# Semaphore accounting of the run-selection (pick) pipeline in layer 0's scan of the GNN kernel

A Trainium2 kernel in raw Bass, reviewed for correctness before it was run.

## The reference

~~~python
import numpy as np
import jax
import jax.numpy as jnp
def _softmax(x, axis=-1):
    return jax.nn.softmax(x, axis=axis)
def _gelu(x):
    return jax.nn.gelu(x, approximate=True)
def _silu(x):
    return jax.nn.silu(x)
def _sigmoid(x):
    return jax.nn.sigmoid(x)
def _layernorm(x, axis=-1, eps=1e-05):
    m = jnp.mean(x, axis=axis, keepdims=True)
    v = jnp.var(x, axis=axis, keepdims=True)
    return (x - m) / jnp.sqrt(v + eps)
def _scatter_add(tgt, idx, src, axis=0):
    return tgt.at[idx].add(src)
def _segment_sum(src, seg, n):
    return jax.ops.segment_sum(src, seg, n)
kernel_name = 'mk_gnn_preln_d1_gnn_r16_14283c'
def setup_inputs(seed: int=0):
    np.random.seed(seed)
    _w = jnp.asarray
    def _rec_inputs():
        import jax
        import jax.numpy as jnp
        _gk = jax.random.key(seed)
        x = -0.000202 + 1 * jax.random.normal(jax.random.fold_in(_gk, 1), (6250, 128), jnp.float32)
        src = jax.random.randint(jax.random.fold_in(_gk, 2), (200000,), 0, 6250, jnp.int32)
        dst = jnp.minimum((6250 * jax.random.uniform(jax.random.fold_in(_gk, 3), (200000,)) ** 2.0).astype(jnp.int32), 99999)
        _o = jnp.argsort(dst, stable=True)
        src = src[_o]
        dst = dst[_o]
        return (x, src, dst)
    x, src, dst = _rec_inputs()
    def _L0_gnn_setup():
        import jax, jax.numpy as jnp
        import numpy as np
        N = 3125
        E = 50000
        DIN = 128
        H = 256
        DOUT = 128
        NEG_SLOPE = 0.01
        def _lin(key, din, dout):
            return jax.random.normal(key, (din, dout), jnp.float32) * (1.0 / np.sqrt(din))
        def _sage_conv(x, src, dst, Wl, bl, Wr):
            agg = jax.ops.segment_max(x[src], dst, num_segments=x.shape[0])
            agg = jnp.where(jnp.isfinite(agg), agg, 0.0)
            return agg @ Wl + bl + x @ Wr
        key = jax.random.key(seed)
        ks = jax.random.split(key, 10)
        return {'x': jax.random.normal(ks[0], (N, DIN), jnp.float32), 'edge_index': jax.random.randint(ks[1], (2, E), 0, N, dtype=jnp.int64), 'Wl1': _lin(ks[2], DIN, H), 'bl1': jnp.zeros((H,), jnp.float32), 'Wr1': _lin(ks[3], DIN, H), 'Wl2': _lin(ks[4], H, H), 'bl2': jnp.zeros((H,), jnp.float32), 'Wr2': _lin(ks[5], H, H), 'Wl3': _lin(ks[6], H, DOUT), 'bl3': jnp.zeros((DOUT,), jnp.float32), 'Wr3': _lin(ks[7], H, DOUT)}
    _L0_gnn_all = _L0_gnn_setup()
    _L0_gnn_in = {k: v for k, v in _L0_gnn_all.items() if k in ('Wl1', 'bl1', 'Wr1', 'Wl2', 'bl2', 'Wr2', 'Wl3', 'bl3', 'Wr3')}
    del _L0_gnn_all
    return {'x': x, 'src': src, 'dst': dst, 'L0_gnn_Wl1': _L0_gnn_in['Wl1'], 'L0_gnn_bl1': _L0_gnn_in['bl1'], 'L0_gnn_Wr1': _L0_gnn_in['Wr1'], 'L0_gnn_Wl2': _L0_gnn_in['Wl2'], 'L0_gnn_bl2': _L0_gnn_in['bl2'], 'L0_gnn_Wr2': _L0_gnn_in['Wr2'], 'L0_gnn_Wl3': _L0_gnn_in['Wl3'], 'L0_gnn_bl3': _L0_gnn_in['bl3'], 'L0_gnn_Wr3': _L0_gnn_in['Wr3']}
def reference(x, src, dst, L0_gnn_Wl1, L0_gnn_bl1, L0_gnn_Wr1, L0_gnn_Wl2, L0_gnn_bl2, L0_gnn_Wr2, L0_gnn_Wl3, L0_gnn_bl3, L0_gnn_Wr3):
    import jax
    import jax.numpy as jnp
    def _L0_gnn_ref(x, edge_index, Wl1, bl1, Wr1, Wl2, bl2, Wr2, Wl3, bl3, Wr3):
        import jax, jax.numpy as jnp
        import numpy as np
        N = 3125
        E = 50000
        DIN = 128
        H = 256
        DOUT = 128
        NEG_SLOPE = 0.01
        def _lin(key, din, dout):
            return jax.random.normal(key, (din, dout), jnp.float32) * (1.0 / np.sqrt(din))
        def _sage_conv(x, src, dst, Wl, bl, Wr):
            agg = jax.ops.segment_max(x[src], dst, num_segments=x.shape[0])
            agg = jnp.where(jnp.isfinite(agg), agg, 0.0)
            return agg @ Wl + bl + x @ Wr
        src, dst = (edge_index[0], edge_index[1])
        h = jax.nn.leaky_relu(_sage_conv(x, src, dst, Wl1, bl1, Wr1), NEG_SLOPE)
        h = jax.nn.leaky_relu(_sage_conv(h, src, dst, Wl2, bl2, Wr2), NEG_SLOPE)
        h = jax.nn.leaky_relu(_sage_conv(h, src, dst, Wl3, bl3, Wr3), NEG_SLOPE)
        return h
    edge_index = jnp.stack([src, dst])
    h = jnp.maximum(_layernorm(x, axis=-1), 0.0)
    x = x + _L0_gnn_ref(h, edge_index, L0_gnn_Wl1, L0_gnn_bl1, L0_gnn_Wr1, L0_gnn_Wl2, L0_gnn_bl2, L0_gnn_Wr2, L0_gnn_Wl3, L0_gnn_bl3, L0_gnn_Wr3)
    return x
_drawn_inputs = setup_inputs
def setup_inputs(seed=0):
    import zlib
    import numpy as np
    out = dict(_drawn_inputs(seed))
    spreads = {'L0_gnn_bl1': (0.0, 0.27), 'L0_gnn_bl2': (0.0, 0.1), 'L0_gnn_bl3': (0.0, 0.285)}
    factors = {}
    for name, (base, spread) in spreads.items():
        noise = np.random.default_rng([zlib.crc32(name.encode()), seed]).standard_normal(out[name].shape)
        drawn = base * np.exp(spread * noise) if base else spread * noise
        out[name] = jnp.asarray(drawn.astype(out[name].dtype))
    for name, factor in factors.items():
        out[name] = (out[name] * factor).astype(out[name].dtype)
    return out
~~~

## The kernel before

This version deadlocked:

~~~text
DeadlockException: Deadlock detected!
simulate(): machine quiescent with 5 timeline(s) still parked — deadlock:
  core 0 I-418: parked on SemWait { wait: SyncWait { sync_type: semaphore, id: 130, ant_name: Some("block_scanned"), wait_mode: sem_ge_reg, wait_value: None, wait_reg: Some("Pool_tmp_414") }, receive_overhead_ns: 8 }
  core 0 I-5397: parked on SemWait { wait: SyncWait { sync_type: semaphore, id: 142, ant_name: Some("selected"), wait_mode: sem_ge_reg, wait_value: None, wait_reg: Some("Activation_tmp_5394") }, receive_overhead_ns: 4 }
  core 0 I-6333: parked on SemWait { wait: SyncWait { sync_type: semaphore, id: 141, ant_name: Some("pick_ready"), wait_mode: sem_ge_reg, wait_value: None, wait_reg: Some("DVE_tmp_2492") }, receive_overhead_ns: 11 }
  core 0 I-6367: parked on SemWait { wait: SyncWait { sync_type: semaphore, id: 141, ant_name: Some("pick_ready"), wait_mode: sem_ge_reg, wait_value: None, wait_reg: Some("PE_tmp_4260") }, receive_overhead_ns: 12 }
  core 0 I-6405: parked on SemWait { wait: SyncWait { sync_type: semaphore, id: 130, ant_name: Some("block_scanned"), wait_mode: sem_ge_reg, wait_value: None, wait_reg: Some("SP_tmp_5881") }, receive_overhead_ns: 0 }
  Core 0: DVE waits for an instruction of its own.
  The program has branches, so an instruction said to be still to come may never run.
[cut]
~~~

Parts that the change does not touch are left out, as marked.

~~~python
from contextlib import ExitStack
import concourse.bass as bass
from concourse import mybir
ALU = mybir.AluOpType
ACT = mybir.ActivationFunctionType
AXIS = mybir.AxisListType
F32 = mybir.dt.float32
BF16 = mybir.dt.bfloat16
I32 = mybir.dt.int32
U32 = mybir.dt.uint32
P = 128
BLOCKS = 7
BLOCK_COLS = 8
RING_COLS = BLOCKS * BLOCK_COLS
CHAINS = 4
RUNS = CHAINS * P
BANK = 512
GROUPS = RING_COLS // CHAINS
BLOCK_GROUPS = BLOCK_COLS // CHAINS
TURNS = 2 * GROUPS + 1
TAIL_TILES = 10
STORES = 5
ACT_TILES = 8
DMA = 16
LOWEST = -3.4028234663852886e38
TOP_EXPONENT = 0x7F000000
SLOPE = 0.01
EPS = 1e-5
NO_NODE = 1 << 20
TILE_MASK = 0x7FFFFF80
def gnn_program(nc, x, src, dst, weights, out):
    NODES, F_IN = x.shape
    RUN = src.shape[1]
    COLS = CHAINS * RUN
    TILES = NODES // P
    STEPS = -(-COLS // RING_COLS)
    LAST = COLS - (STEPS - 1) * RING_COLS
    TAIL_STEPS = TILES // TAIL_TILES
    PAIRS = TILES // 2
# ... lines 40 to 42 left out
    F_MAX = max(max(s) for s in shapes)
    KC_MAX = F_MAX // P
    NO_EDGES = P * COLS
    PATCHED = NO_EDGES + 1
    LOG_ROWS = PATCHED + RUNS
    SIGNED = STEPS * BLOCKS + 1
# ... lines 49 to 54 left out
    LANDED = [DMA * ((STEPS - 1) * BLOCK_COLS + width(b, True)) for b in range(BLOCKS)]
    LOGGED = [DMA * (STEPS - 1 + (width(b, True) > 0)) for b in range(BLOCKS)]
    tables = [nc.dram_tensor(f"features_{l}", (NODES, s[0]), F32).ap() for l, s in enumerate(shapes)]
    widths = sorted({s[0] for s in shapes})
    logs = {w: nc.dram_tensor(f"running_max_log_{w}", (LOG_ROWS, w), F32).ap() for w in widths}
    with ExitStack() as ctx:
        def sb(name, shape, dt=F32):
            return ctx.enter_context(nc.sbuf_tensor(name, shape, dt))
        def ps(name, shape, dt=F32):
            return ctx.enter_context(nc.psum_tensor(name, shape, dt))
        def sem(name):
            return ctx.enter_context(nc.semaphore(name))
# ... lines 67 to 81 left out
        PICK = CHAINS * 2 * P
# ... lines 83 to 160 left out
        logged = [sem(f"logged{b}") for b in range(BLOCKS)]
        pick_lower, pick_upper, pick_ready = sem("pick_lower"), sem("pick_upper"), sem("pick_ready")
        selected, upto_counted, below_counted = sem("selected"), sem("upto_counted"), sem("below_counted")
        run_kept = sem("run_kept")
# ... lines 165 to 180 left out
        BINS = NODES + 1
        SLOTS = BINS + P
        next_row = nc.dram_tensor("sort_next_row", (SLOTS, 1), F32).ap()
        sorted_src = nc.dram_tensor("sorted_src", (P * COLS, 1), I32).ap()
        sorted_dst = nc.dram_tensor("sorted_dst", (P * COLS, 1), I32).ap()
# ... lines 186 to 200 left out
        LAYERS = len(shapes)
        LOADS = 2 + 2 * CHAINS
        CONSTS = 15 + 2 * CHAINS
        PREP = 20 + 2 * CHAINS
        ENDS = 11
        N_WEIGHTS = 3 * LAYERS * DMA
        PER_OUT = PAIRS // STORES * DMA
# ... lines 208 to 221 left out
        def _(pool):
# ... lines 223 to 225 left out
            def sort_group(g, place):
# ... lines 227 to 236 left out
                pool.wait_ge(sort_keyed, n + 1)
                pool.sem_inc(sort_open, 1)
                pool.indirect_dma_start(s_f[:, 1:2], None, next_row,
                                        bass.IndirectOffsetOnAxis(ap=s_int[:, 2:3].bitcast(U32), axis=0)
                                        ).then_inc(sort_fetched, DMA)
                pool.wait_ge(sort_placed, n + 1)
                pool.sem_inc(sort_open, 1)
                pool.indirect_dma_start(next_row,
                                        bass.IndirectOffsetOnAxis(ap=s_int[:, 3:4].bitcast(U32), axis=0),
# ... lines 246 to 250 left out
                pool.wait_ge(sort_put[0], n * DMA + DMA)
                pool.sem_inc(sort_open, 1)
            pool.wait_ge(unsorted_known, 1)
            with pool.If(pool.value_load(unsorted[0:1, 0:1], min_val=0, max_val=1 << 24)):
# ... lines 255 to 278 left out
            for l, (w, _n) in enumerate(shapes):
# ... lines 280 to 284 left out
                def gather(i, first, last):
                    for b in used_blocks(last):
                        pool.wait_ge(block_scanned, i * BLOCKS + (SIGNED * l + b + 1))
                        if not first:
                            pool.wait_ge(logged[b], i * DMA + LOGGED[b] * l)
                        pool.sem_inc(gathers_open, 1)
                        for u in range(width(b, last)):
                            c = b * BLOCK_COLS + u
# ... lines 293 to 312 left out
                pool.wait_ge(ends_step, ENDS)
                pool.sem_inc(ends_open, 1)
                for t in range(TILES):
                    pool.indirect_dma_start(
# ... lines 317 to 320 left out
        def _(dve):
# ... lines 322 to 327 left out
            else:
                dve.sem_inc(const_done, 1)
            dve.memset(incoming[:, :, :], LOWEST).then_inc(const_done, 1)
            dve.memset(empty_row[:, :], LOWEST).then_inc(const_done, 1)
# ... lines 332 to 383 left out
            def sort_group(g, place):
# ... lines 385 to 394 left out
                dve.scalar_tensor_tensor(out=s_prior, in0=lane[:, 0:P], scalar=part[:, 0:1], in1=s_equal,
                                         op0=ALU.is_lt, op1=ALU.mult).then_inc(sort_v, 1)
                dve.tensor_reduce(s_f[:, 3:4], s_equal, AXIS.X, ALU.add).then_inc(sort_v, 1)
                dve.wait_ge(sort_v, n * done + 5)
                dve.tensor_reduce(s_f[:, 2:3], s_prior, AXIS.X, ALU.add).then_inc(sort_w, 1)
                dve.wait_ge(sort_w, n * 4 + 1)
                dve.wait_ge(sort_fetched, n * DMA + DMA)
                dve.tensor_tensor(s_f[:, 4:5], s_f[:, 1:2], s_f[:, 3:4], ALU.add).then_inc(sort_w, 1)
                dve.tensor_tensor(s_int[:, 4:5], s_f[:, 1:2], s_f[:, 2:3], ALU.add).then_inc(sort_w, 1)
                dve.scalar_tensor_tensor(out=s_f[:, 5:6], in0=s_f[:, 2:3], scalar=1.0, in1=s_f[:, 3:4],
                                         op0=ALU.add, op1=ALU.is_equal).then_inc(sort_w, 1)
                dve.wait_ge(sort_w, n * 4 + 4)
                dve.tensor_scalar(s_f[:, 6:7], part[:, 0:1], float(BINS), None, ALU.add).then_inc(sort_x, 1)
                dve.wait_ge(sort_x, n * 3 + 1)
                dve.tensor_tensor(s_f[:, 7:8], s_f[:, 0:1], s_f[:, 6:7], ALU.subtract).then_inc(sort_x, 1)
                dve.wait_ge(sort_x, n * 3 + 2)
                dve.tensor_tensor(s_f[:, 7:8], s_f[:, 7:8], s_f[:, 5:6], ALU.mult).then_inc(sort_x, 1)
                dve.wait_ge(sort_x, n * 3 + 3)
                dve.tensor_tensor(s_int[:, 3:4], s_f[:, 7:8], s_f[:, 6:7], ALU.add).then_inc(sort_placed, 1)
                dve.wait_ge(sort_put[0], n * DMA + DMA)
                if place:
                    dve.wait_ge(sort_put[1], g * DMA + DMA)
                    dve.wait_ge(sort_put[2], g * DMA + DMA)
                dve.sem_inc(sort_free, 1)
            dve.wait_ge(order_summed, 1)
            dve.tensor_copy(unsorted[:, :], back_ps[:, 0:1]).then_inc(unsorted_known, 1)
            dve.wait_ge(unsorted_known, 1)
            with dve.If(dve.value_load(unsorted[0:1, 0:1], min_val=0, max_val=1 << 24)):
                dve.wait_ge(h0_stored, DMA * TAIL_STEPS)
                dve.memset(bin_counts, 0.0).then_inc(sort_bins, 1)
                dve.wait_ge(sort_done, DMA)
                dve.sem_inc(sort_free, 1)
                with dve.Fori(0, COLS) as g:
                    sort_group(g, False)
                dve.wait_ge(sort_done, 2 * DMA)
                dve.memset(bin_starts[:, 0:1], 0.0).then_inc(sort_bins, 1)
                dve.tensor_tensor_scan(bin_starts[:, 1:SLOTS], bin_counts[:, 0:SLOTS - 1],
                                       bin_counts[:, 0:SLOTS - 1], 0.0, ALU.add, ALU.max
                                       ).then_inc(sort_bins, 1)
                dve.wait_ge(sort_done, 3 * DMA)
                with dve.Fori(0, COLS) as g:
                    sort_group(g, True)
                dve.wait_ge(sort_done, DMA * (3 + LOADS))
            dve.tensor_copy(src_turns, src_runs.rearrange("p (h j) -> p h j", h=CHAINS)).then_inc(prep_done, 1)
            dve.wait_ge(prep_done, 1)
            dve.tensor_copy(stage[:, 0:BLOCKS - 1, :],
                            src_t[:, 0:(BLOCKS - 1) * BLOCK_COLS].rearrange("p (b u) -> p b u", u=BLOCK_COLS)
                            ).then_inc(block_scanned, BLOCKS - 1)
            scratch = restart[:, :].bitcast(I32)
            scratch_ints = scratch.rearrange("p (h j) -> p h j", h=CHAINS)
            dve.tensor_scalar(scratch, dst_t, P - 1, None, ALU.bitwise_and).then_inc(prep_done, 1)
            dve.tensor_copy(run_start[:, :], dst_runs[:, :, 0]).then_inc(prep_done, 1)
            dve.tensor_copy(bounds[:, 0, :], dst_runs[:, :, 0]).then_inc(prep_done, 1)
            dve.tensor_copy(bounds[:, 1, :], next_first[:, :]).then_inc(prep_done, 1)
            dve.wait_ge(prep_done, 5)
            dve.tensor_copy(dst_low[:, :, 0:RUN], scratch_ints).then_inc(prep_done, 1)
            dve.tensor_copy(dst_low[:, :, RUN + 2], scratch_ints[:, :, 0]).then_inc(prep_done, 1)
            dve.memset(bounds[0:1, 0, 0:1], -1.0).then_inc(prep_done, 1)
            dve.tensor_tensor(joins[:, :], dst_runs[:, :, 0], prev_last[:, :], ALU.is_equal).then_inc(prep_done, 1)
            dve.wait_ge(prep_done, 9)
            dve.tensor_scalar(scratch, dst_t, TILE_MASK, None, ALU.bitwise_and).then_inc(prep_done, 1)
            for e in range(2):
                dve.scalar_tensor_tensor(
                    out=pick_bounds[:, e, :].rearrange("p (i h) -> p i h", h=CHAINS),
                    in0=lane[:, 0:PAIRS].unsqueeze(2).to_broadcast([P, PAIRS, CHAINS]), scalar=-2.0 * P,
                    in1=bounds[:, e, :].unsqueeze(1).to_broadcast([P, PAIRS, CHAINS]),
                    op0=ALU.mult, op1=ALU.add).then_inc(prep_done, 1)
            dve.wait_ge(prep_done, 12)
            dve.tensor_copy(dst_high[:, :, 0:RUN], scratch_ints).then_inc(prep_done, 1)
            dve.tensor_copy(dst_high[:, :, RUN + 2], scratch_ints[:, :, 0]).then_inc(prep_done, 1)
            dve.wait_ge(prep_done, 14)
            for h in range(CHAINS):
                dve.tensor_scalar(scratch_runs[:, h, :], dst_runs[:, h, :], run_start[:, h:h + 1], None,
                                  ALU.is_equal).then_inc(prep_done, 1)
            dve.wait_ge(prep_done, 14 + CHAINS)
            dve.tensor_reduce(lead[:, :], scratch_runs, AXIS.X, ALU.add).then_inc(prep_done, 1)
            dve.wait_ge(prep_done, 15 + CHAINS)
            for h in range(CHAINS):
                dve.tensor_scalar(lead_row[:, h:h + 1], lead[:, h:h + 1], float(CHAINS), float(h - CHAINS),
                                  ALU.mult, ALU.add).then_inc(prep_done, 1)
            dve.scalar_tensor_tensor(out=passes[:, :], in0=lead[:, :], scalar=float(RUN),
                                     in1=joins[:, :], op0=ALU.is_equal, op1=ALU.mult).then_inc(prep_done, 1)
            dve.tensor_tensor(restart_turns[:, :, 1:RUN], dst_runs[:, :, 1:RUN], dst_runs[:, :, 0:RUN - 1],
                              ALU.not_equal).then_inc(prep_done, 1)
            dve.wait_ge(prep_done, 17 + 2 * CHAINS)
            dve.tensor_scalar(patch_row[:, :], lead_row[:, :], part[:, 1:2], None, ALU.add).then_inc(prep_done, 1)
            dve.tensor_scalar(restart_turns[:, :, 1:RUN], restart_turns[:, :, 1:RUN], LOWEST, None,
                              ALU.mult).then_inc(prep_done, 1)
            dve.memset(restart_turns[:, :, 0], LOWEST).then_inc(prep_done, 1)
            dve.wait_ge(prep_done, PREP)
            dve.tensor_copy(restart_ps, restart[:, 0:RING_COLS]).then_inc(restart_staged, 1)
            for h in range(CHAINS):
                dve.tensor_scalar(diag[:, 0, h, :], ident[:, :], joins[:, h:h + 1], None,
                                  ALU.mult).then_inc(join_diag, 1)
                dve.tensor_scalar(diag[:, 1, h, :], ident[:, :], passes[:, h:h + 1], None,
                                  ALU.mult).then_inc(join_diag, 1)
            dve.wait_ge(join_spread, 1)
            dve.tensor_scalar(join_row[:, :, :].rearrange("p a b -> p (a b)"), carry_ps[:, 0:2 * RUNS],
                              -LOWEST, LOWEST, ALU.mult, ALU.add).then_inc(join_diag, 1)
            for l, (w, n) in enumerate(shapes):
                kc = w // P
                def group(g):
                    at = g % GROUPS * CHAINS * w
                    return ring[:, at:at + CHAINS * w]
                across = [P, CHAINS, 2 * P]
                def pick_slot(i):
                    return picks[:, bass.ds(i * PICK, PICK)].rearrange("p (h v) -> p h v", h=CHAINS)
                def pick_from(i):
                    dve.tensor_tensor(pick_slot(i), lane[:, :].unsqueeze(1).to_broadcast(across),
                                      pick_bounds[:, 0, bass.ds(i * CHAINS, CHAINS)].unsqueeze(2).to_broadcast(across),
                                      ALU.is_ge).then_inc(pick_lower, 1)
                def pick_not_below(i):
                    dve.wait_ge(pick_ready, i + 1)
                    dve.tensor_tensor(not_below[:, :, :], lane[:, :].unsqueeze(1).to_broadcast(across),
                                      pick_bounds[:, 1, bass.ds(i * CHAINS, CHAINS)].unsqueeze(2).to_broadcast(across),
                                      ALU.is_ge).then_inc(pick_upper, 1)
                def pick_below(i):
                    dve.wait_ge(pick_lower, i + 1)
                    dve.wait_ge(pick_upper, i + 1)
                    dve.tensor_tensor(pick_slot(i), pick_slot(i), not_below[:, :, :],
                                      ALU.subtract).then_inc(pick_ready, 1)
                def stage_block(i, b, ahead):
                    dve.tensor_copy(stage[:, b, :],
                                    src_t[:, bass.ds((i + ahead) * RING_COLS + b * BLOCK_COLS, BLOCK_COLS)]
                                    ).then_inc(block_scanned, 1)
                def scan_step(i, last, picking):
                    groups = LAST // CHAINS if last else GROUPS
                    for g in range(groups):
                        b, k = divmod(g, BLOCK_GROUPS)
                        carried = TURNS if g == 0 else 0
                        dve.wait_ge(turn, carried + 2 * g)
                        dve.tensor_tensor(
                            sum_ps[:, 0:CHAINS * w].rearrange("p (h f) -> p h f", h=CHAINS),
                            group(g - 1).rearrange("p (h f) -> p h f", h=CHAINS),
                            restart_ps[:, g * CHAINS:(g + 1) * CHAINS].unsqueeze(2).to_broadcast([P, CHAINS, w]),
                            ALU.add).then_inc(turn, 1)
                        if g == groups - 1:
                            dve.wait_ge(turn, 2 * g + 1)
                            nxt = 0 if last else (i + 1) * RING_COLS
                            dve.tensor_copy(restart_ps, restart_all[:, bass.ds(nxt, RING_COLS)]).then_inc(turn, 1)
                        columns = CHAINS * (k + 1) if last else width(b, last)
                        if last or k == 0:
                            dve.wait_ge(landed[b], i * (DMA * BLOCK_COLS) + (LANDED[b] * l + DMA * columns))
                        dve.wait_ge(turn, carried + 2 * g + 1)
                        dve.tensor_tensor(group(g), sum_ps[:, 0:CHAINS * w], group(g), ALU.max).then_inc(turn, 1)
                        if k == 0:
                            dve.wait_ge(turn, carried + 2 * g + 1)
                            if b == 0:
                                dve.sem_inc(turn, -TURNS)
                                stage_block(i, BLOCKS - 1, 0)
                            elif last:
                                stage_block(0, b - 1, 0)
                            else:
                                stage_block(i, b - 1, 1)
                        elif picking and b == 1:
                            pick_from(i)
                        elif picking and b == 2:
                            pick_not_below(i)
                        elif picking and b == 3:
                            pick_below(i)
                    if last:
                        dve.wait_ge(turn, 2 * groups + 1)
                        dve.sem_inc(turn, -(2 * groups + 1))
                        dve.sem_inc(block_scanned, 1)
                def end_rows():
                    dve.wait_ge(below_counted, TILES + 2)
                    dve.wait_ge(run_kept, TILES)
                    of_run, of_chain, first = run_id[:, :, 0], run_id[:, :, 1], run_id[:, :, 2]
                    dve.tensor_tensor(own_edges[:, :], upto[:, :], below[:, :], ALU.subtract).then_inc(ends_step, 1)
                    dve.scalar_tensor_tensor(out=in_run[:, :], in0=of_run, scalar=float(COLS), in1=of_chain,
                                             op0=ALU.mult, op1=ALU.add).then_inc(ends_step, 1)
                    dve.scalar_tensor_tensor(out=in_patch[:, :], in0=of_run, scalar=float(CHAINS), in1=of_chain,
                                             op0=ALU.mult, op1=ALU.add).then_inc(ends_step, 1)
                    dve.tensor_tensor(leads_run[:, :], first, node[:, 0, :], ALU.is_equal).then_inc(ends_step, 1)
                    dve.wait_ge(ends_step, 4)
                    dve.scalar_tensor_tensor(out=in_run[:, :], in0=upto[:, :], scalar=CHAINS / 2, in1=in_run[:, :],
                                             op0=ALU.mult, op1=ALU.add).then_inc(ends_step, 1)
                    dve.wait_ge(ends_step, 5)
                    dve.tensor_scalar(in_run[:, :], in_run[:, :], float(COLS // 2 - CHAINS - NO_EDGES), None,
                                      ALU.add).then_inc(ends_step, 1)
                    dve.wait_ge(ends_step, 6)
                    dve.scalar_tensor_tensor(out=in_patch[:, :], in0=in_patch[:, :], scalar=float(PATCHED - NO_EDGES),
                                             in1=in_run[:, :], op0=ALU.add, op1=ALU.subtract).then_inc(ends_step, 1)
                    dve.wait_ge(ends_step, 7)
                    dve.tensor_tensor(in_patch[:, :], in_patch[:, :], leads_run[:, :], ALU.mult).then_inc(ends_step, 1)
                    dve.wait_ge(ends_step, 8)
                    dve.tensor_tensor(in_run[:, :], in_run[:, :], in_patch[:, :], ALU.add).then_inc(ends_step, 1)
                    dve.wait_ge(ends_step, 9)
                    dve.scalar_tensor_tensor(out=in_run[:, :], in0=own_edges[:, :], scalar=0.0,
                                             in1=in_run[:, :], op0=ALU.is_gt, op1=ALU.mult).then_inc(ends_step, 1)
                    dve.wait_ge(ends_step, 10)
                    dve.tensor_scalar(end_row[:, 0:TILES], in_run[:, :], float(NO_EDGES), None,
                                      ALU.add).then_inc(ends_step, 1)
                dve.wait_ge(const_done, CONSTS)
                if l == 0:
                    dve.wait_ge(restart_staged, 1)
                    dve.wait_ge(h0_stored, DMA * TAIL_STEPS)
                dve.memset(group(GROUPS - 1), 0.0).then_inc(turn, TURNS)
                if l == 0:
                    with dve.Fori(0, PAIRS) as i:
                        scan_step(i, False, True)
                    with dve.Fori(PAIRS, STEPS - 1) as i:
                        scan_step(i, False, False)
                    end_rows()
                else:
                    with dve.Fori(0, STEPS - 1) as i:
                        scan_step(i, False, False)
                scan_step(STEPS - 1, True, False)
                dve.wait_ge(carry_turned, l + 1)
                dve.wait_ge(join_diag, 2 * CHAINS + 1)
                for c in range(kc):
                    dve.tensor_tensor_scan(carry_scan[:, c, :], join_row[:, 1, :],
                                           carry_ps[:, c * RUNS:(c + 1) * RUNS], 0.0,
                                           ALU.add, ALU.max).then_inc(join_step, 1)
                for c in range(kc):
                    before = sum(s[0] for s in shapes[:l]) // P
                    dve.wait_ge(join_step, before + c + 1)
                    dve.tensor_tensor(incoming[:, c, 1:RUNS], carry_scan[:, c, 0:RUNS - 1],
                                      join_row[:, 0, 1:RUNS], ALU.add).then_inc(incoming_ready, 1)
                dve.wait_ge(incoming_turned, l + 1)
                dve.wait_ge(patch_landed, DMA * CHAINS * (l + 1))
                dve.tensor_tensor(patch[:, 0:CHAINS * w], patch[:, 0:CHAINS * w], back_ps[:, 0:CHAINS * w],
                                  ALU.max).then_inc(patched, 1)
                def mask(q):
                    b = q % 3
                    dve.wait_ge(agg_turned, PAIRS * l + q + 1)
                    dve.tensor_scalar(finite[b][:, 0:2 * w], turn_ps[b][:, 0:2 * w].bitcast(I32),
                                      TOP_EXPONENT, TOP_EXPONENT, ALU.bitwise_and, ALU.bitwise_xor
                                      ).then_inc(mask_done, 1)
                def guard(q):
                    b = q % 3
                    dve.wait_ge(mask_done, PAIRS * l + q + 1)
                    dve.wait_ge(agg_zeroed, PAIRS * l + 3 + max(0, q - 2))
                    dve.sem_inc(guard_open, 1)
                    dve.copy_predicated(agg[b][:, 0:2 * w], finite[b][:, 0:2 * w], turn_ps[b][:, 0:2 * w]
                                        ).then_inc(agg_done, 1)
                def add_own(q):
                    b = q % 3
                    dve.wait_ge(z_ready, PAIRS * l + q + 1)
                    dve.tensor_tensor(z_sum[b][:, 0:2 * n], mm_ps[b][:, 0:2 * n],
                                      own[:, q * 2 * n:(q + 1) * 2 * n], ALU.add).then_inc(sum_done, 1)
                def leaky(q):
                    b = q % 3
                    kept = PER_OUT * l + DMA * (q // STORES)
                    dve.wait_ge(sum_done, PAIRS * l + q + 1)
                    if l < LAYERS - 1:
                        if kept:
                            dve.wait_ge(h_stored[q % STORES], kept)
                        dve.scalar_tensor_tensor(out=h_out[q % STORES][:, 0:2 * n], in0=z_sum[b][:, 0:2 * n],
                                                 scalar=SLOPE, in1=z_sum[b][:, 0:2 * n],
                                                 op0=ALU.mult, op1=ALU.max).then_inc(h_done, 1)
                    else:
                        dve.scalar_tensor_tensor(out=mm_ps[b][:, 0:2 * n], in0=z_sum[b][:, 0:2 * n],
                                                 scalar=SLOPE, in1=z_sum[b][:, 0:2 * n],
                                                 op0=ALU.mult, op1=ALU.max).then_inc(leaked, 1)
                def residual(q):
                    b = q % 3
                    dve.wait_ge(leaked, q + 1)
                    dve.wait_ge(h_stored[q % STORES], PER_OUT * l + DMA * (q // STORES))
                    dve.tensor_tensor(h_out[q % STORES][:, 0:2 * n], mm_ps[b][:, 0:2 * n],
                                      own[:, TILES * n + q * 2 * n:TILES * n + (q + 1) * 2 * n],
                                      ALU.add).then_inc(h_done, 1)
                dve.wait_ge(own_done, TILES * (l + 1))
                if l == LAYERS - 1:
                    dve.wait_ge(residual_loaded, DMA)
                for q in range(PAIRS + 2):
                    if q < PAIRS:
                        mask(q)
                    if q >= 2:
                        leaky(q - 2)
                    if q < PAIRS:
                        guard(q)
                    if 1 <= q <= PAIRS:
                        add_own(q - 1)
                    if q >= 2 and l == LAYERS - 1:
                        residual(q - 2)
        @block.tensor
        def _(pe):
            pe.sem_inc(below_counted, 2)
            pe.wait_ge(order_checked, 3)
            pe.matmul(back_ps[:, 0:1], ones[:, :], disorder[:, :], start=True, stop=True).then_inc(order_summed, 1)
            pe.wait_ge(join_diag, 2 * CHAINS)
            for f in range(2):
                for h in range(CHAINS):
                    mm = pe.matmul(carry_ps[:, (f * CHAINS + h) * P:(f * CHAINS + h + 1) * P], ones[:, :],
                                   diag[:, f, h, :], start=True, stop=True)
            mm.then_inc(join_spread, 1)
            pe.wait_ge(weights_loaded, N_WEIGHTS)
            pe.wait_ge(join_diag, 2 * CHAINS + 1)
            for l, (w, n) in enumerate(shapes):
                kc = w // P
                def own_turn(j, p):
                    pe.wait_ge(in_loaded[p], j * DMA + DMA * (PAIRS * l + 1))
                    for c in range(kc):
                        turn = pe.transpose(turn_ps[0][:, c * P:(c + 1) * P],
                                            h_in[p][:, c * P:(c + 1) * P], ident[:, :])
                    turn.then_inc(in_turned, 1)
                def own_project(j, p):
                    pe.wait_ge(in_copied, j * 2 + (TILES * l + p + 1))
                    for c in range(kc):
                        pe.matmul(mm_ps[p][:, 0:n], h_turned[p][:, c, :], wr_sb[l][:, c, :],
                                  start=(c == 0), stop=False)
                    pe.matmul(mm_ps[p][:, 0:n], ones[0:1, :], b_sb[l][:, :],
                              start=False, stop=True).then_inc(own_mm, 1)
                def own_pair(j):
                    for p in range(2):
                        own_turn(j, p)
                        own_project(j, p)
                def select_run(i, p):
                    pe.wait_ge(below_counted, i * 2 + (p + 1))
                    for h in range(CHAINS):
                        chosen = picks[:, bass.ds(i * PICK + (h * 2 + p) * P, P)]
                        pe.matmul(sel_ps[p][:, 0:RUN + 3], chosen, dst_low[:, h, :], start=(h == 0), stop=False)
                        mm = pe.matmul(sel_ps[p][:, 0:RUN + 3], chosen, dst_high[:, h, :],
                                       start=False, stop=(h == CHAINS - 1))
                    mm.then_inc(selected, 1)
                with pe.Fori(0, PAIRS) as i:
                    if l == 0:
                        pe.wait_ge(pick_ready, i + 2)
                        for p in range(2):
                            select_run(i, p)
                    own_pair(i)
                if l == 0:
                    pe.wait_ge(below_counted, TILES + 2)
                pe.wait_ge(block_scanned, SIGNED * (l + 1) + BLOCKS - 1)
                for c in range(kc):
                    for h in range(CHAINS):
                        f = (LAST - CHAINS + h) * w + c * P
                        turn = pe.transpose(carry_ps[:, (c * CHAINS + h) * P:(c * CHAINS + h + 1) * P],
                                            ring[:, f:f + P], ident[:, :])
                turn.then_inc(carry_turned, 1)
                pe.wait_ge(incoming_ready, sum(s[0] for s in shapes[:l + 1]) // P)
                for c in range(kc):
                    for h in range(CHAINS):
                        turn = pe.transpose(back_ps[:, h * w + c * P:h * w + (c + 1) * P],
                                            incoming[:, c, h * P:(h + 1) * P], ident[:, :])
                turn.then_inc(incoming_turned, 1)
                def turn_pair(q):
                    b = q % 3
                    if q >= 3:
                        pe.wait_ge(agg_done, PAIRS * l + q - 2)
                    for t in range(2):
                        k = 2 * q + t
                        pe.wait_ge(end_landed[k], DMA * (l + 1))
                        for c in range(kc):
                            turn = pe.transpose(turn_ps[b][:, t * w + c * P:t * w + (c + 1) * P],
                                                ring[:, k * w + c * P:k * w + (c + 1) * P], ident[:, :])
                    turn.then_inc(agg_turned, 1)
                def project_pair(q):
                    b = q % 3
                    pe.wait_ge(agg_done, PAIRS * l + q + 1)
                    if q >= 3:
                        pe.wait_ge(h_done, PAIRS * l + q - 2)
                    for t in range(2):
                        for c in range(kc):
                            mm = pe.matmul(mm_ps[b][:, t * n:(t + 1) * n],
                                           agg[b][:, t * w + c * P:t * w + (c + 1) * P],
                                           wl_sb[l][:, c, :], start=(c == 0), stop=(c == kc - 1))
                    mm.then_inc(z_ready, 1)
                pe.wait_ge(own_done, TILES * (l + 1))
                if l == 0:
                    pe.wait_ge(ends_step, ENDS)
                turn_pair(0)
                for q in range(1, PAIRS):
                    turn_pair(q)
                    project_pair(q - 1)
                project_pair(PAIRS - 1)
        @block.scalar
        def _(act):
            def deviation(s):
                t = slice(s * TAIL_TILES, (s + 1) * TAIL_TILES)
                act.wait_ge(var_done, TAIL_TILES * (s + 1))
                nc.scalar.activation(std[:, t], mean_var[:, t, 1], ACT.Sqrt, bias=eps[:, 0:1]).then_inc(std_done, 1)
            act.wait_ge(const_done, CONSTS)
            deviation(0)
            for s in range(TAIL_STEPS):
                if s < TAIL_STEPS - 1:
                    deviation(s + 1)
                act.wait_ge(norm_ready, 2 * (s + 1))
                for k in range(s * TAIL_TILES, s * TAIL_TILES + ACT_TILES):
                    nc.scalar.activation(h0_all[:, k, :], x_all[:, k, :], ACT.Relu, bias=shift[:, k:k + 1],
                                         scale=rstd[:, k:k + 1]).then_inc(h0_done, 1)
            act.sem_inc(upto_counted, 1)
            act.wait_ge(join_diag, 2 * CHAINS + 1)
            for b in range(3):
                nc.scalar.activation(agg[b][:, :], zeros[:, :], ACT.Copy).then_inc(agg_zeroed, 1)
            for l, (w, n) in enumerate(shapes):
                if l == 0:
                    act.wait_ge(h0_stored, DMA * TAIL_STEPS)
                else:
                    for b in range(STORES):
# ... lines 786 to 879 left out
def kernel(**inputs):
# ... lines 881 to 905 left out
    given = {
        name: nc.dram_tensor(name, a.shape, mybir.dt.from_np(a.dtype), kind="ExternalInput").ap()
        for name, a in arrays.items()
    }
    out = nc.dram_tensor("out", (rows, arrays["L0_gnn_Wl3"].shape[1]), F32, kind="ExternalOutput").ap()
# ... lines 911 to 915 left out
~~~

## The change

The kernel builds, for each pair of node tiles, a 0/1 matrix that selects the run holding a node's last edge. VectorE makes it in three steps spread over one scan step, guarded by `pick_lower`, `pick_upper` and `pick_ready`, and TensorE consumes it. The previous version stopped with VectorE and TensorE parked on `pick_ready`. The change gives `pick_ready` a starting credit of one in layer 0, so that the first use of the single `not_below` buffer finds it free and the thresholds `i + 1` and `i + 2` line up with the trips.

~~~diff
--- before.py
+++ after.py
@@ -586,8 +586,9 @@
                     dve.tensor_scalar(end_row[:, 0:TILES], in_run[:, :], float(NO_EDGES), None,
                                       ALU.add).then_inc(ends_step, 1)
                 dve.wait_ge(const_done, CONSTS)
                 if l == 0:
+                    dve.sem_inc(pick_ready, 1)
                     dve.wait_ge(restart_staged, 1)
                     dve.wait_ge(h0_stored, DMA * TAIL_STEPS)
                 dve.memset(group(GROUPS - 1), 0.0).then_inc(turn, TURNS)
                 if l == 0:
~~~

## The check

The check is the build for the chip, then a run in the instruction-level simulator with its race detector on. The run must end, and the outputs must be finite and agree with the reference within bounds. The ways it can end:

A. it passes
B. a data race: two accesses to the same memory (SBUF, PSUM or DRAM) that nothing orders, a PSUM bank conflict among them
C. a semaphore race: a wait that different increments can meet, or an increment or clear that is not ordered with a wait and can change what the wait sees
D. deadlock or hang: instructions wait on each other for ever, whether the build finds the cycle, the simulator stops, or the run times out
E. NaN or inf turns up in an output or on the way
F. wrong values: finite, but they differ from the reference by more than the check allows
G. a read of memory that was never written or still holds another tile's data, or an access out of bounds
H. the build refuses the kernel: no space, an operand or instruction that the hardware rules do not allow, or a check of the builder such as low-precision accumulation
I. the chip stops the program with an error

## The review, before the run

**The old stop.** At trip 0 `pick_not_below` executes `dve.wait_ge(pick_ready, i + 1)`, which needs 1. The only increment shown was in `pick_below(0)`, later on the same queue. That explains the message that DVE waits for an instruction of its own. The other four parked waits follow from it. Pool and SP need `block_scanned`, PE needs `pick_ready`, and ACT needs `selected`, which PE increments.

**Counts on `pick_ready`.** The credit is issued once, under `if l == 0`, outside any `Fori`. `pick_below` adds 1 in each of the `PAIRS` trips.
- Before trip i's `pick_not_below` the value reaches 1 + i, and the wait is i + 1.
- After `pick_below(i)` it is i + 2, which is PE's `pe.wait_ge(pick_ready, i + 2)`.
- If the nodes are padded to 6400, PAIRS is 25. PE's last wait is then 26 and the final value is 26.
- With `BLOCK_GROUPS` = 2, the `elif` arms for b = 1, 2, 3 are taken only at k = 1, so each pick step runs once a trip, in order.

**Premature release.** The credit precedes the waits on `restart_staged` and `h0_stored`. PE's smallest threshold is 2, so the credit alone releases nothing on PE. The wait for 1 is on the DVE queue, after the credit in program order.

**Semaphore race.** Every increment of `pick_ready` in the code shown comes from the DVE queue. The credit precedes `pick_below(0)`. Each `pick_below(i)` follows a wait that needs `pick_below(i-1)` complete. No threshold can be met by another set of increments. There is no clear or decrement. Priming of this kind is already used in `pe.sem_inc(below_counted, 2)` and `act.sem_inc(upto_counted, 1)`.

**Buffers.**
- `not_below` is one buffer. Its overwrite at trip i waits until `pick_below(i-1)`, its reader, has finished. The credit leaves that guard exact instead of loosening it.
- `pick_slot(i)` is a separate slice per trip. `pick_below` waits for `pick_lower` and `pick_upper` at i + 1 before it updates the slice. PE reads it only after i + 2.
- `pick_bounds`, `dst_low` and `dst_high` are finished before `dve.wait_ge(prep_done, PREP)`. PE inherits that order through `pick_ready`.

**Downstream, reached only now.**
- `select_run(i, p)` waits for `below_counted` at 2i + p + 1 against a credit of 2, which matches two `sel_ps` buffers. The final wait, `TILES + 2`, equals the credit plus one count per tile.
- `end_rows` waits for the same total and for `run_kept` at `TILES`, after the DVE loop has issued all picks. PE and ACT can therefore drain without further help from DVE.
- `block_scanned` starts at 6, gains 7 a step, and gains 1 at the end of a layer. That is 6 + `SIGNED`·(l+1), exactly PE's `SIGNED * (l + 1) + BLOCKS - 1`.
- The range `Fori(PAIRS, STEPS - 1)` is 25 to 27 if RUN is 391 (COLS 1564, STEPS 28, LAST 52), so it is not negative. Thirteen groups in the last step still stage all seven blocks.

**PSUM.** The change touches no bank. The sharing of `sel_ps`, `carry_ps`, `turn_ps` and `back_ps` lies in omitted lines. The waits on `below_counted` before the carry transposes, and on `join_diag` before the layers, are what such sharing would need.

**Numerics.** The difference of two comparisons gives 1 for `bound0 <= v < bound1`, one run per node. Splitting dst into its low 7 bits and its multiples of 128 keeps the selection exact even in bf16. No operand or shape changes, and the previous version had already built and begun simulating.

**Least trusted place.** The omitted ACT loop that turns `selected` into `upto_counted`, `below_counted` and `run_kept` runs past its first wait only now. A miscount or bank overlap there would have been hidden by the earlier stop. The visible totals on the PE and DVE sides agree with one increment per tile, and nothing visible contradicts it.

Chances: A 0.83, B 0.04, C 0.04, D 0.04, E 0.005, F 0.025, G 0.01, H 0.005, I 0.005.

Forecast: A

## The result

The version failed with a semaphore race.

~~~text
SemaphoreRace: DVE (I-2790) waits for semaphore $122 landed0 >= 3520, which can be met by Pool (I-566) (incremented it to 3472), Pool (I-569) (incremented it to 3488), Pool (I-572) (incremented it to 3504), Pool (I-575) (incremented it to 3520) and also by Pool (I-578) (incremented it to 3536), Pool (I-581) (incremented it to 3552), Pool (I-584) (incremented it to 3568), Pool (I-587) (incremented it to 3584): on hardware the wait may pass after either.
~~~

## The repair

A later version passed the same check. Against the failing version:

~~~diff
--- before.py
+++ after.py
@@ -526,37 +526,36 @@
                         dve.tensor_tensor(
                             sum_ps[:, 0:CHAINS * w].rearrange("p (h f) -> p h f", h=CHAINS),
                             group(g - 1).rearrange("p (h f) -> p h f", h=CHAINS),
                             restart_ps[:, g * CHAINS:(g + 1) * CHAINS].unsqueeze(2).to_broadcast([P, CHAINS, w]),
                             ALU.add).then_inc(turn, 1)
                         if g == groups - 1:
                             dve.wait_ge(turn, 2 * g + 1)
                             nxt = 0 if last else (i + 1) * RING_COLS
                             dve.tensor_copy(restart_ps, restart_all[:, bass.ds(nxt, RING_COLS)]).then_inc(turn, 1)
-                        columns = CHAINS * (k + 1) if last else width(b, last)
-                        if last or k == 0:
-                            dve.wait_ge(landed[b], i * (DMA * BLOCK_COLS) + (LANDED[b] * l + DMA * columns))
-                        dve.wait_ge(turn, carried + 2 * g + 1)
-                        dve.tensor_tensor(group(g), sum_ps[:, 0:CHAINS * w], group(g), ALU.max).then_inc(turn, 1)
                         if k == 0:
                             dve.wait_ge(turn, carried + 2 * g + 1)
                             if b == 0:
-                                dve.sem_inc(turn, -TURNS)
                                 stage_block(i, BLOCKS - 1, 0)
                             elif last:
                                 stage_block(0, b - 1, 0)
                             else:
                                 stage_block(i, b - 1, 1)
-                        elif picking and b == 1:
+                            dve.wait_ge(landed[b], i * (DMA * BLOCK_COLS) + (LANDED[b] * l + DMA * width(b, last)))
+                        dve.wait_ge(turn, carried + 2 * g + 1)
+                        dve.tensor_tensor(group(g), sum_ps[:, 0:CHAINS * w], group(g), ALU.max).then_inc(turn, 1)
+                        if g == 0:
+                            dve.sem_inc(turn, -TURNS)
+                        if picking and k and b == 1:
                             pick_from(i)
-                        elif picking and b == 2:
+                        elif picking and k and b == 2:
                             pick_not_below(i)
-                        elif picking and b == 3:
+                        elif picking and k and b == 3:
                             pick_below(i)
                     if last:
                         dve.wait_ge(turn, 2 * groups + 1)
                         dve.sem_inc(turn, -(2 * groups + 1))
                         dve.sem_inc(block_scanned, 1)
                 def end_rows():
                     dve.wait_ge(below_counted, TILES + 2)
                     dve.wait_ge(run_kept, TILES)
                     of_run, of_chain, first = run_id[:, :, 0], run_id[:, :, 1], run_id[:, :, 2]
~~~

## Which parts matter

Each of these was run through the same check:

- only the part of the repair at lines 535 to 539 (from `columns = CHAINS * (k + 1) if last else width(b, last)`) of the failing version: deadlocked ("DeadlockException: Deadlock detected! / simulate(): machine quiescent with 7 timeline(s) still parked — deadlock: /   core 0 I-2476: parked on SemWait { wait: SyncWait { sync_type: semaphore, id: 129, ant_name: Some("turn"), wait_mode: sem_ge_imm, wait_value: Some(2), wait_reg: None }, receive_overhead_ns: 7 }")
- only the part of the repair at lines 543 to 543 (from `dve.sem_inc(turn, -TURNS)`) of the failing version: failed with a data race ("RaceCondition: Single-core race (core 0) / READ(ring) without proper synchronization with prior op WRITE(ring) which is DVE instruction #194, but this READ is only synchronized with DVE instructions through #193. / Prior Instruction I-2470 : DVE TensorTensor wait:S[turn]>=30 out=[dt.float32@ring_set:[[14336, 128], [1, 512]]] in=[dt.float32@banks_set+1536:[[4096, 128], [1, 512]], dt.float32@ring_set:[[14336, 128], [1, 512]]] op=AluOpType.max  update:S[turn]++1")
- only the part of the repair at lines 549 to 553 (from `elif picking and b == 1:`) of the failing version: deadlocked ("DeadlockException: Deadlock detected! / simulate(): machine quiescent with 6 timeline(s) still parked — deadlock: /   core 0 I-2484: parked on SemWait { wait: SyncWait { sync_type: semaphore, id: 129, ant_name: Some("turn"), wait_mode: sem_ge_imm, wait_value: Some(30), wait_reg: None }, receive_overhead_ns: 7 }")
- the repair without its part at lines 535 to 539 (from `columns = CHAINS * (k + 1) if last else width(b, last)`) of the failing version: failed with a data race ("RaceCondition: Single-core race (core 0) / READ(ring) without proper synchronization with prior op WRITE(ring) which is DVE instruction #194, but this READ is only synchronized with DVE instructions through #193. / Prior Instruction I-2470 : DVE TensorTensor wait:S[turn]>=30 out=[dt.float32@ring_set:[[14336, 128], [1, 512]]] in=[dt.float32@banks_set+1536:[[4096, 128], [1, 512]], dt.float32@ring_set:[[14336, 128], [1, 512]]] op=AluOpType.max  update:S[turn]++1")
- the repair without its part at lines 543 to 543 (from `dve.sem_inc(turn, -TURNS)`) of the failing version: deadlocked ("DeadlockException: Deadlock detected! / simulate(): machine quiescent with 6 timeline(s) still parked — deadlock: /   core 0 I-2481: parked on SemWait { wait: SyncWait { sync_type: semaphore, id: 129, ant_name: Some("turn"), wait_mode: sem_ge_imm, wait_value: Some(30), wait_reg: None }, receive_overhead_ns: 7 }")
- the repair without its part at lines 549 to 553 (from `elif picking and b == 1:`) of the failing version: read memory that it had not written, or went out of bounds ("RuntimeError: Attempt to read data for sbuf tensor ring (id: 6) accessed memory that's partially uninitialized")

## Why

The fault is in the scan's wait for gathered columns, which the change did not touch:

`columns = CHAINS * (k + 1) if last else width(b, last)`
`if last or k == 0:`
`dve.wait_ge(landed[b], i * (DMA * BLOCK_COLS) + (LANDED[b] * l + DMA * columns))`

In an ordinary step VectorE waits once per block, at k = 0, for all eight columns. In the last step it waits for four columns at k = 0 and, in the six full blocks, for eight at k = 1.

The message pins the place. A full step adds 16 · 8 = 128 to `landed0`. The values 3472 to 3584 are 3456 + 16 up to 3456 + 128, and 3456 = 27 · 128, so i = STEPS - 1 = 27. The threshold is 3456 + 16 · 4 = 3520, with l = 0, b = 0, k = 0. It is no multiple of 128, so no ordinary step could give it.

Pool's loop `for u in range(width(b, last))` issues the block's columns as separate transfers. The message lists eight of them on this one semaphore. The author's count of four means "the first four columns" only if transfers complete in issue order. Nothing orders them, so any four, or partial counts of several, can bring the value to 3520. `group(0)` may then be read before its own columns have arrived.

The earlier version parked at `pick_ready` before any last step, which hid this. The added credit did its work: the run got through to layer 0's last step.

In the repair the cure is the single wait `DMA * width(b, last)` under `k == 0`. At the same place the threshold becomes 3456 + 128 = 3584, which only all eight completions reach. This removes the race itself, since the value then says that every column has landed. The rest moves staging ahead of the landed wait and the max; the `-TURNS` decrement, which stood between the max and the staging, still follows the max.

The runs of parts do not isolate the cure, because the parts cut one move of code into pieces.
- Lines 535 to 539 alone delete the max. `turn` goes 29, 30, then 1 after the decrement, and g = 1 waits for 2 for ever.
- Line 543 alone leaves `turn` high, so g = 1's wait for 2 passes without the max of g = 0. That is the data race.
- Lines 549 to 553 alone add a second max. After the first, `turn` is 31 and the decrement makes it 2. The added wait for 30, later in the same queue, cannot be met.
- Without 535 to 539 both maxes remain. The second one's wait for 30 is already met by the add, so it reads `ring` unordered with the first.
- Without 543 the decrement comes before the wait for 30, leaving 1.
- Without 549 to 553 there is neither max nor landed wait, and the ring is read before it is filled.

So these runs show only that the pieces must move together. A smaller repair that the reading supports is `columns = width(b, last)` with `if k == 0:` and the order otherwise unchanged (not run). Ordinary steps already use that order and drew no complaint in layer 0. Whether the earlier staging is also needed for anything but overlap is not settled.

## On a chip

Yes, it could do harm: the page "DMA: Bandwidth & Descriptors" of the Trainium skill states that transfers in flight on one semaphore can fill the count with each other's early completions, and it reports stale data measured that way on trn2. By the code, the max could then take old ring contents for gathered rows, and a late transfer could overwrite its result, giving wrong maxima.

## The review in hindsight

The review was right about `pick_ready`: the credit cured the deadlock, and its counts hold. The miss came under "Downstream, reached only now." That list recounts `below_counted`, `run_kept` and `block_scanned` but never mentions `landed`, although the last scan step was also reached only now. The review did look at that step, in "Thirteen groups in the last step still stage all seven blocks", and that sentence checked only staging.

The question it asked of `pick_ready`, whether a threshold can "be met by another set of increments", was not put to `landed[b]`. The printed code would have answered it. `columns = CHAINS * (k + 1) if last else width(b, last)` asks for half a block, while `for u in range(width(b, last))` and the `LANDED` formula count one transfer per column. Half of eight transfers on one semaphore does not name which half.

The least-trusted place was the omitted ScalarE loop, although this wait was in plain view.

## What to carry to other kernels

When a change removes a deadlock, recheck every wait the program can now reach, including special forms such as a last-trip branch, and not only the semaphore that was mended. Where several transfers share a semaphore, compare each threshold with the value the semaphore has when every transfer that may have been issued by then has landed. Where nothing orders the transfers, a threshold below that total does not say which of them have landed. Either wait for the whole batch or give each part its own semaphore, and check in both cases that no later transfer on that semaphore can start before the wait has passed, unless its issuer has itself waited for the counted transfers.
